# A change to a kernel

A Trainium2 kernel in Tile. Each change is traced through the code before it is run; then its result is given, and at the end why.

## The inputs

From the reference program:

~~~python
kernel_name = 'mk_adj_ffn_d2_adj_256_032f1b'
~~~

The reference program's inputs, by name, type and shape:

~~~text
x: float32 [128, 64, 256]
adj: int32 [128, 64, 64]
L0_gnn_W: float32 [256, 256]
L0_gnn_a: float32 [512, 1]
L0_ffn_router_w: float32 [8, 256]
L0_ffn_w1: float32 [8, 256, 256]
L0_ffn_b1: float32 [8, 256]
L0_ffn_w2: float32 [8, 256, 256]
L0_ffn_b2: float32 [8, 256]
L1_gnn_W: float32 [256, 256]
L1_gnn_a: float32 [512, 1]
L1_ffn_Wg: float32 [256, 8]
L1_ffn_bg: float32 [8]
L1_ffn_bias: float32 [8]
L1_ffn_W1: float32 [8, 256, 512]
L1_ffn_b1: float32 [8, 512]
L1_ffn_W2: float32 [8, 512, 256]
L1_ffn_b2: float32 [8, 256]
~~~

## The kernel

This version passes the check below.

~~~python
from contextlib import ExitStack
import concourse.bass as bass
import concourse.tile as tile
from concourse import mybir
from concourse.masks import make_identity, make_upper_triangular
from concourse._compat import with_exitstack
F32 = mybir.dt.float32
I32 = mybir.dt.int32
AF = mybir.ActivationFunctionType
ALU = mybir.AluOpType
AX = mybir.AxisListType
SP = mybir.EngineType.SP
ORDERED = {SP, mybir.EngineType.PE, mybir.EngineType.DVE, mybir.EngineType.Activation}
P = 128
NG = 64
D = 256
KD = D // P
E = 8
TT = 4
TB = TT * P
NEG_BIG = 9000000000000000.0
LN_EPS = 1e-5
ALPHA = 0.2
SL = 256
ST = SL // P
ROW = [D + 2, D + 4]
META = D
@with_exitstack
def adj_ffn_kernel(
    ctx: ExitStack,
    tc: tile.TileContext,
    x: bass.AP,
    adj: bass.AP,
    gnn_w: list,
    gnn_a: list,
    router: list,
    w1: list,
    b1: list,
    w2: list,
    b2: list,
    bg: bass.AP,
    gbias: bass.AP,
    out: bass.AP,
):
    nc = tc.nc
    N = x.shape[0]
    NT = N // P
    NB = N // TB
    CUT = NB // 2 + 1
    CAP = N + 2 * SL
    SB = 2 * TB // SL
    FIRST = 3
    LAG = 2
    SR = SB * LAG
    SF = SR + E - 1
    KS = (2 * LAG + 2) * SB // 2
    HC = [w.shape[2] // P for w in w1]
    O2 = [KD * h * P for h in HC]
    OB2 = [o + h * D for o, h in zip(O2, HC)]
    OB1 = [o + D for o in OB2]
    WC = [o + h for o, h in zip(OB1, HC)]
    const = ctx.enter_context(tc.tile_pool(name="const", bufs=1))
    work = ctx.enter_context(tc.tile_pool(name="work", bufs=3))
    small = ctx.enter_context(tc.tile_pool(name="small", bufs=2))
    slot = ctx.enter_context(tc.tile_pool(name="slot", bufs=2))
    ps_c = ctx.enter_context(tc.tile_pool(name="ps_c", bufs=2, space=bass.MemoryType.PSUM))
    ps_s = ctx.enter_context(tc.tile_pool(name="ps_s", bufs=1, space=bass.MemoryType.PSUM))
    x_t = x.rearrange("(b t p) d -> b p t d", t=TT, p=P)
    adj_t = adj.rearrange("(b t p) j -> b p t j", t=TT, p=P)
    out_t = out.rearrange("(b t p) d -> b p t d", t=TT, p=P)
    def dram(name, shape):
        return nc.dram_tensor(name, shape, F32, kind="Internal").ap()
    lists = [dram(f"lists{l}", (E * CAP + E * SL, ROW[l])) for l in range(2)]
    bcat = [dram(f"bcat{l}", (E, P, D + HC[l])) for l in range(2)]
    mid = dram("mid", (N, D))
    res = [dram(f"res{i}", (2 * N, D)) for i in range(2)]
    mid_t = mid.rearrange("(b t p) d -> b p t d", t=TT, p=P)
    res_t = [r.rearrange("(b t p k) d -> b p t (k d)", t=TT, p=P, k=2) for r in res]
    sums_t = [mid_t, out_t]
    def part(b):
        return int(b >= CUT)
    ctx.enter_context(tc.manual_schedule(engines=ORDERED))
    ident = const.tile([P, P], F32, name="ident")
    make_identity(nc, ident)
    imod = const.tile([P, NG], F32, name="imod")
    nc.gpsimd.tensor_tensor(imod, ident[:, 0:NG], ident[:, NG : 2 * NG], ALU.add)
    same = const.tile([P, P], F32, name="same")
    nc.gpsimd.memset(same, 0.0)
    for g in range(2):
        r = slice(g * NG, (g + 1) * NG)
        nc.gpsimd.memset(same[r, r], 1.0)
    nhalf = const.tile([P, TT], F32, name="nhalf")
    nc.gpsimd.memset(nhalf, -0.5)
    before = const.tile([P, P], F32, name="before")
    make_upper_triangular(nc, before, 1.0, diag=False)
    ones = const.tile([P, P], F32, name="ones")
    nc.gpsimd.memset(ones, 1.0)
    order = const.tile([P, E], F32, name="order")
    eidx = const.tile([P, 2 * E + 1], F32, name="eidx")
    start = const.tile([P, E], F32, name="start")
    upto = const.tile([P, E, E], F32, name="upto")
    nc.gpsimd.memset(upto, 0.0)
    for e in range(E):
        nc.gpsimd.memset(order[:, e : e + 1], float(E - e))
        nc.gpsimd.memset(start[:, e : e + 1], float(e * CAP))
        nc.gpsimd.memset(upto[:, e, 0 : e + 1], 1.0)
    for e in range(2 * E + 1):
        nc.gpsimd.memset(eidx[:, e : e + 1], float(e))
    pad = const.tile([P, ST, ROW[1]], F32, name="pad")
    nc.gpsimd.memset(pad, 0.0)
    nc.gpsimd.memset(pad[:, :, META : META + 1], float(2 * N))
    nc.gpsimd.memset(pad[:, :, META + 1 : META + 2], -1.0)
    pT_bd = [const.tile([P, TT, P], F32, name=f"pT_bd{i}") for i in range(3)]
    for t in pT_bd:
        nc.gpsimd.memset(t, 0.0)
    gw, av = [], []
    def load_gw(l):
        gw.append(const.tile([P, KD, D + 2], F32, name=f"gw{l}"))
        av.append(const.tile([P, KD, 2], F32, name=f"av{l}"))
        nc.sync.dma_start(
            out=gw[l][:, :, 0:D], in_=gnn_w[l].rearrange("(k p) f -> p k f", p=P)
        )
        nc.sync.dma_start(out=av[l], in_=gnn_a[l])
    def make_gw(l):
        wt = work.tile([P, KD, D], F32, tag="xt", name=f"wt{l}", bufs=2)
        for o in range(KD):
            pt = ps_c.tile([P, D], F32, tag="a", name=f"pwt{l}_{o}")
            for k in range(KD):
                nc.tensor.transpose(
                    pt[:, k * P : (k + 1) * P], gw[l][:, k, o * P : (o + 1) * P], ident
                )
            nc.scalar.copy(wt[:, o, :], pt)
        for k in range(KD):
            pa = ps_c.tile([P, 2], F32, tag="a", name=f"pa{l}_{k}")
            for o in range(KD):
                nc.tensor.matmul(
                    pa,
                    lhsT=wt[:, o, k * P : (k + 1) * P],
                    rhs=av[l][:, o, :],
                    start=(o == 0),
                    stop=(o == KD - 1),
                )
            nc.scalar.copy(gw[l][:, k, D : D + 2], pa)
    rw = [const.tile([P, KD, E], F32, name=f"rw{l}") for l in range(2)]
    gb2 = const.tile([P, 2, E], F32, name="gb2")
    def load_router():
        for l in range(2):
            nc.sync.dma_start(out=rw[l], in_=router[l].rearrange("(k p) e -> p k e", p=P))
        nc.sync.dma_start(out=gb2[:, 0, :], in_=bg.partition_broadcast(P))
        nc.sync.dma_start(out=gb2[:, 1, :], in_=gbias.partition_broadcast(P))
    def counted(name, shape, pattern, base, mult):
        ti = work.tile(shape, I32, tag="ee", name=f"{name}_i")
        nc.gpsimd.iota(ti, pattern=pattern, base=base, channel_multiplier=mult)
        t = const.tile(shape, F32, name=name)
        nc.vector.tensor_copy(t, ti)
        return t
    def gather_biases(l):
        tb = work.tile([P, E, D + HC[l]], F32, tag="yb", name=f"tb{l}", bufs=2)
        nc.sync.dma_start(
            out=tb[:, :, 0:D],
            in_=b2[l].rearrange("e d -> (e d)").partition_broadcast(P).rearrange(
                "p (e d) -> p e d", e=E
            ),
        )
        nc.sync.dma_start(out=tb[:, :, D : D + HC[l]], in_=b1[l])
        if l == 0:
            nc.vector.tensor_scalar(tb[:, :, 0:D], tb[:, :, 0:D], -2.0, None, ALU.add)
        return tb
    def put_biases(l, tb):
        nc.sync.dma_start(out=bcat[l].rearrange("e p d -> p e d"), in_=tb)
    def ln_stats(xb, name):
        st = small.tile([P, TT, 6], F32, tag="st", name=f"st_{name}")
        mv = small.tile([P, TT, 2], F32, tag="mv", name=f"mv_{name}", bufs=4)
        for t in range(TT):
            nc.vector.bn_stats(st[:, t, :], xb[:, t, :])
            nc.vector.bn_aggr(mv[:, t, :], st[:, t, :])
        ve = small.tile([P, TT], F32, tag="ve", name=f"ve_{name}")
        nc.vector.tensor_scalar(ve, mv[:, :, 1], LN_EPS, None, ALU.add)
        rs = small.tile([P, TT], F32, tag="rs", name=f"rs_{name}", bufs=4)
        nc.gpsimd.tensor_tensor(rs, ve, nhalf, ALU.pow)
        return mv, rs
    def ln_apply(xb, stats, outs, name):
        mv, rs = stats
        nb = small.tile([P, TT], F32, tag="nb", name=f"nb_{name}", bufs=4)
        nc.vector.scalar_tensor_tensor(nb, mv[:, :, 0], -1.0, rs, ALU.mult, ALU.mult)
        for t in range(TT):
            nc.scalar.activation(
                outs(t), xb[:, t, :], AF.Identity, bias=nb[:, t : t + 1], scale=rs[:, t : t + 1]
            )
        return nb
    def transposed(src, tag, ptag, name, both):
        xt = work.tile([P, KD, TB], F32, tag=tag, name=f"xt_{name}", bufs=2)
        for k in range(KD):
            pt = ps_c.tile([P, TB], F32, tag=ptag, name=f"pt_{name}_{k}")
            for t in range(TT):
                nc.tensor.transpose(
                    pt[:, t * P : (t + 1) * P], src[:, t, k * P : (k + 1) * P], ident
                )
            if k % 2 == 0 and not both:
                nc.vector.tensor_copy(xt[:, k, :], pt)
            else:
                nc.scalar.copy(xt[:, k, :], pt)
        return xt
    def attend(l, b, blk):
        name = f"g{l}_{b}"
        xs, yb, ai = blk["in"]
        for i in range(2):
            for t in range(TT * l * i // 2, TT * l * (i + 1) // 2):
                for k in range(2):
                    nc.vector.scalar_tensor_tensor(
                        xs[:, t, :],
                        yb[:, t, k * D : (k + 1) * D],
                        cs[:, b * TT + t, k : k + 1],
                        xs[:, t, :],
                        ALU.mult,
                        ALU.add,
                    )
            yield
        stats = ln_stats(xs, name)
        m = work.tile([P, TT, NG], F32, tag="cap", name=f"cap_{name}")
        nc.gpsimd.tensor_scalar(m, ai, 0.0, -NEG_BIG, ALU.is_le, ALU.mult)
        yield
        xn = work.tile([P, TT, D], F32, tag="xn", name=f"xn_{name}", bufs=2)
        ln_apply(xs, stats, lambda t: xn[:, t, :], name)
        yield
        xt = transposed(xn, "xt", "a", name, l == 0 and b < FIRST)
        yield
        wh = work.tile([P, TT, D + 2], F32, tag="wh", name=f"wh_{name}")
        for t in range(TT):
            pw = ps_c.tile([P, D + 2], F32, tag="a", name=f"pw_{name}_{t}")
            for k in range(KD):
                nc.tensor.matmul(
                    pw,
                    lhsT=xt[:, k, t * P : (t + 1) * P],
                    rhs=gw[l][:, k, :],
                    start=(k == 0),
                    stop=(k == KD - 1),
                )
            nc.scalar.copy(wh[:, t, :], pw)
        yield
        sm2 = work.tile([P, TT, NG], F32, tag="sm2", name=f"sm2_{name}")
        nc.vector.tensor_tensor(
            sm2,
            imod.unsqueeze(1).to_broadcast([P, TT, NG]),
            wh[:, :, D + 1 : D + 2].to_broadcast([P, TT, NG]),
            ALU.mult,
        )
        yield
        pe = ps_c.tile([P, TT, NG], F32, tag="a", name=f"pe_{name}")
        nc.tensor.matmul(pe, lhsT=same, rhs=sm2, start=True, stop=False)
        nc.tensor.matmul(
            pe,
            lhsT=ident,
            rhs=wh[:, :, D : D + 1].to_broadcast([P, TT, NG]),
            start=False,
            stop=True,
        )
        ee = work.tile([P, TT, NG], F32, tag="ee", name=f"ee_{name}")
        if l == 1:
            nc.scalar.copy(ee, pe)
            nc.vector.scalar_tensor_tensor(ee, ee, ALPHA, ee, ALU.mult, ALU.max)
            nc.vector.tensor_tensor(ee, ee, m, ALU.add)
        else:
            nc.vector.tensor_tensor(ee, pe, m, ALU.add)
        mx = small.tile([P, TT], F32, tag="emx", name=f"emx_{name}")
        nc.vector.tensor_reduce(mx, ee, AX.X, ALU.max, negate=True)
        sm = small.tile([P, TT], F32, tag="esm", name=f"esm_{name}")
        for t in range(TT):
            nc.scalar.activation(
                ee[:, t, :], ee[:, t, :], AF.Exp, bias=mx[:, t : t + 1],
                accum_out=sm[:, t : t + 1],
            )
        yield
        rc = small.tile([P, TT], F32, tag="erc", name=f"erc_{name}")
        nc.vector.reciprocal(rc, sm)
        nc.vector.tensor_tensor(ee, ee, rc.unsqueeze(2).to_broadcast([P, TT, NG]), ALU.mult)
        yield
        pp = ps_c.tile([NG, TT, P], F32, tag="a", name=f"pp_{name}")
        for t in range(TT):
            nc.tensor.transpose(pp[:, t, :], ee[:, t, :], ident)
        pT = pT_bd[(NB * l + b) % 3]
        nc.vector.tensor_copy(pT[0:NG, :, 0:NG], pp[:, :, 0:NG])
        nc.scalar.copy(pT[NG:P, :, NG:P], pp[:, :, NG:P])
        yield
        po, ex = [], []
        for h in range(TT // 2):
            po.append(ps_c.tile([P, 2, D], F32, tag="a", name=f"po_{name}_{h}"))
            for j in range(2):
                nc.tensor.matmul(
                    po[h][:, j, :],
                    lhsT=pT[:, 2 * h + j, :],
                    rhs=wh[:, 2 * h + j, 0:D],
                    start=True,
                    stop=True,
                )
            ex.append(work.tile([P, 2, D], F32, tag="ex", name=f"ex_{name}_{h}"))
            nc.scalar.activation(ex[h], po[h], AF.Exp)
        yield
        xb = work.tile([P, TT, D], F32, tag="xb", name=f"xb_{name}")
        blk["xb"] = xb
        rs = [slice(2 * h, 2 * h + 2) for h in range(TT // 2)]
        for h, r in enumerate(rs):
            nc.vector.scalar_tensor_tensor(xb[:, r, :], po[h], 0.0, xs[:, r, :], ALU.max, ALU.add)
        yield
        for h, r in enumerate(rs):
            nc.vector.scalar_tensor_tensor(
                xb[:, r, :], ex[h], 1.0, xb[:, r, :], ALU.min, ALU.add
            )
    def largest(lg, name):
        mx = small.tile([P, TT], F32, tag="mx", name=f"mx_{name}", bufs=4)
        nc.vector.tensor_reduce(mx, lg, AX.X, ALU.max)
        eq = small.tile([P, TT, E], F32, tag="eq", name=f"eq_{name}")
        nc.vector.tensor_tensor(
            eq, lg, mx.unsqueeze(2).to_broadcast([P, TT, E]), ALU.is_equal
        )
        nc.vector.tensor_tensor(
            eq, eq, order.unsqueeze(1).to_broadcast([P, TT, E]), ALU.mult
        )
        mo = small.tile([P, TT], F32, tag="mo", name=f"mo_{name}", bufs=4)
        nc.vector.tensor_reduce(mo, eq, AX.X, ALU.max)
        oh = small.tile([P, TT, E], F32, tag="oh", name=f"oh_{name}", bufs=4)
        nc.vector.tensor_tensor(
            oh, eq, mo.unsqueeze(2).to_broadcast([P, TT, E]), ALU.is_equal
        )
        return mx, mo, oh
    cs = const.tile([P, NT, 2], F32, name="cs")
    base = [start, start]
    done = [None, None]
    written = [[], []]
    filled = [[], []]
    summed = []
    def unordered(group, ins, keep=()):
        tc.declare_no_dep(
            ins.ins, group=group, keep=[i.ins for i in keep], reason="different rows"
        )
        tc.add_to_no_dep_group(group, ins.ins)
    def route(l, b, blk):
        name = f"r{l}_{b}"
        xb = blk["xb"]
        stats = ln_stats(xb, name)
        yield
        tn = work.tile([P, TT, ROW[1]], F32, tag="tn", name=f"tn_{name}")
        nb = ln_apply(xb, stats, lambda t: tn[:, t, 0:D], name)
        if l == 0:
            rs1 = small.tile([P, TT], F32, tag="rs1", name=f"rs1_{name}")
            nc.vector.tensor_scalar(rs1, stats[1], 1.0, None, ALU.add)
        yield
        tT = transposed(tn, "tT", "r", name, l == 0 and b < FIRST)
        yield
        pl = ps_c.tile([P, TT, E], F32, tag="r", name=f"pl_{name}")
        for t in range(TT):
            for k in range(KD):
                nc.tensor.matmul(
                    pl[:, t, :],
                    lhsT=tT[:, k, t * P : (t + 1) * P],
                    rhs=rw[l][:, k, :],
                    start=(k == 0),
                    stop=(k == KD - 1),
                )
        lg = small.tile([P, TT, E], F32, tag="lg", name=f"lg_{name}")
        if l == 0:
            nc.vector.tensor_copy(lg, pl)
        else:
            nc.vector.tensor_tensor(lg, pl, gb2[:, 0:1, :].to_broadcast([P, TT, E]), ALU.add)
            nc.vector.tensor_tensor(lg, lg, gb2[:, 1:2, :].to_broadcast([P, TT, E]), ALU.add)
        m1, o1, oh1 = largest(lg, f"{name}a")
        if l == 0:
            for t in range(TT):
                nc.scalar.activation(
                    xb[:, t, :], xb[:, t, :], AF.Identity, bias=nb[:, t : t + 1],
                    scale=rs1[:, t : t + 1],
                )
        ins = nc.gpsimd.dma_start(out=sums_t[l][b], in_=xb)
        if l == 1:
            unordered("sums", ins)
            summed.append(ins)
        yield
        l2 = small.tile([P, TT, E], F32, tag="l2", name=f"l2_{name}")
        nc.vector.scalar_tensor_tensor(l2, oh1, -1e30, lg, ALU.mult, ALU.add)
        m2, o2, oh2 = largest(l2, f"{name}b")
        mm = small.tile([P, TT, E], F32, tag="mm", name=f"mm_{name}")
        nc.vector.tensor_tensor(mm, oh1, oh2, ALU.add)
        q = small.tile([P, TT], F32, tag="q", name=f"q_{name}")
        nc.vector.tensor_tensor(q, m2, m1, ALU.subtract)
        yield
        nc.scalar.activation(q, q, AF.Exp)
        yield
        r = slice(b * TT, (b + 1) * TT)
        c1 = small.tile([P, TT], F32, tag="c1", name=f"c1_{name}")
        nc.vector.tensor_scalar(c1, q, 1.0, None, ALU.add)
        nc.vector.tensor_scalar(
            tn[:, :, META + 1 : META + 2], o1.unsqueeze(2), -1.0, float(E), ALU.mult, ALU.add
        )
        if l == 0:
            nc.vector.tensor_copy(tn[:, :, META : META + 1], token2[:, r].unsqueeze(2))
            w1st, w2nd, less = cs[:, r, 0:1], cs[:, r, 1:2], 0.0
        else:
            nc.vector.tensor_copy(tn[:, :, META : META + 1], token[:, r].unsqueeze(2))
            w1st, w2nd, less = tn[:, :, META + 2 : META + 3], tn[:, :, META + 3 : META + 4], 1.0
        nc.vector.reciprocal(w1st, c1.unsqueeze(2))
        nc.vector.scalar_tensor_tensor(
            w2nd, q.unsqueeze(2), less, w1st, ALU.subtract, ALU.mult
        )
        yield
        pn = ps_c.tile([P, 2, TT * E], F32, tag="r", name=f"pn_{name}")
        mf = mm.rearrange("p t e -> p (t e)")
        nc.tensor.matmul(pn[:, 0, :], lhsT=before, rhs=mf, start=True, stop=True)
        nc.tensor.matmul(pn[:, 1, :], lhsT=ones, rhs=mf, start=True, stop=True)
        at = small.tile([P, TT + 1, E], F32, tag="at", name=f"at_{name}", bufs=3)
        nc.vector.tensor_copy(at[:, 0, :], base[l])
        for t in range(TT):
            nc.vector.tensor_tensor(
                at[:, t + 1, :], at[:, t, :], pn[:, 1, t * E : (t + 1) * E], ALU.add
            )
        base[l] = at[:, TT, :]
        ps = small.tile([P, TT, E], F32, tag="ps", name=f"ps_{name}")
        nc.vector.tensor_tensor(
            ps, pn[:, 0, :].rearrange("p (t e) -> p t e", e=E), at[:, 0:TT, :], ALU.add
        )
        pos = small.tile([P, 2, TT], F32, tag="pos", name=f"pos_{name}")
        for k, oh in enumerate((oh1, oh2)):
            nc.vector.tensor_tensor(oh, oh, ps, ALU.mult)
            nc.vector.tensor_reduce(pos[:, k, :], oh, AX.X, ALU.add)
        ix = small.tile([P, 2, TT], I32, tag="ix", name=f"ix_{name}")
        nc.vector.tensor_copy(ix, pos)
        yield
        wr = []
        for t in range(TT):
            for k in range(2):
                ins = nc.gpsimd.indirect_dma_start(
                    out=lists[l],
                    out_offset=bass.IndirectOffsetOnAxis(ap=ix[:, k, t : t + 1], axis=0),
                    in_=tn[:, t, 0 : ROW[l]],
                    in_offset=None,
                )
                unordered(f"lists{l}", ins, keep=filled[l])
                wr.append(ins)
        written[l].append(wr)
        yield
        if b - (CUT if b >= CUT and l == 0 else 0) >= LAG:
            slots.take(l, b, SB, plan(l, f"p{l}_{b}", SB))
        if b == NB - 1 or (l == 0 and b == CUT - 1):
            bi = small.tile([P, E], I32, tag="bi", name=f"bi{l}_{b}")
            nc.vector.tensor_copy(bi, base[l])
            yield
            for e in range(0, E, 2):
                fill_up(l, bi, range(e, e + 2))
                yield
            slots.take(l, b, SF, rests(l, f"p{l}_{b}r"), True)
    def fill_up(l, bi, es):
        wr = []
        for e in es:
            r = nc.values_load(
                bi[0:1, e : e + 1], engines=[SP], min_val=0, max_val=E * CAP - SL,
                skip_runtime_bounds_check_because="a list ends within its room",
            )
            ins = nc.sync.dma_start(
                out=lists[l][bass.ds(r, SL), :].rearrange("(t p) d -> p t d", p=P),
                in_=pad[:, :, 0 : ROW[l]],
            )
            unordered(f"lists{l}", ins)
            wr.append(ins)
        written[l].append(wr)
        filled[l].extend(wr)
    def waiting(lf, name):
        gt = small.tile([P, E, KS], F32, tag="gt", name=f"gt_{name}")
        nc.vector.tensor_tensor(
            gt,
            lf.unsqueeze(2).to_broadcast([P, E, KS]),
            steps.unsqueeze(1).to_broadcast([P, E, KS]),
            ALU.is_gt,
        )
        ns = small.tile([P, E], F32, tag="ns", name=f"ns_{name}", bufs=3)
        nc.vector.tensor_reduce(ns, gt, AX.X, ALU.add)
        return ns
    def summed_up(out, ns, name):
        cu = small.tile([P, E, E], F32, tag="cu", name=f"cu_{name}")
        nc.vector.tensor_tensor(cu, upto, ns.unsqueeze(1).to_broadcast([P, E, E]), ALU.mult)
        nc.vector.tensor_reduce(out, cu, AX.X, ALU.add)
    def took(l, ns, name):
        du = small.tile([P, E + 1], F32, tag="du", name=f"du2_{name}", bufs=3)
        nc.vector.tensor_copy(du[:, E : E + 1], done[l][:, E : E + 1])
        nc.vector.tensor_tensor(du[:, 0:E], done[l][:, 0:E], ns, ALU.add)
        done[l] = du
    def plan(l, name, n):
        if done[l] is None:
            du = small.tile([P, E + 1], F32, tag="du", name=f"du_{name}", bufs=3)
            nc.vector.tensor_scalar(du, eidx[:, 0 : E + 1], float(CAP // SL), None, ALU.mult)
            done[l] = du
        lf = small.tile([P, E], F32, tag="lf", name=f"lf_{name}")
        nc.vector.scalar_tensor_tensor(lf, done[l][:, 0:E], -float(SL), base[l], ALU.mult, ALU.add)
        nc.vector.tensor_scalar(lf, lf, float(SL - 1), None, ALU.subtract)
        ns = waiting(lf, name)
        cum = small.tile([P, E], F32, tag="cum", name=f"cum_{name}")
        summed_up(cum, ns, name)
        ge = small.tile([P, n, E], F32, tag="ge", name=f"ge_{name}")
        nc.vector.tensor_tensor(
            ge,
            cum.unsqueeze(1).to_broadcast([P, n, E]),
            snum[:, 0:n].unsqueeze(2).to_broadcast([P, n, E]),
            ALU.is_le,
        )
        es = small.tile([P, SF], F32, tag="es", name=f"es_{name}", bufs=5)
        nc.vector.tensor_reduce(es[:, 0:n], ge, AX.X, ALU.add)
        pv = small.tile([P, E], F32, tag="pv", name=f"pv_{name}")
        nc.vector.tensor_tensor(pv, cum, ns, ALU.subtract)
        w = small.tile([P, E], F32, tag="w", name=f"w_{name}")
        nc.vector.tensor_tensor(w, done[l][:, 0:E], pv, ALU.subtract)
        nc.vector.tensor_tensor(
            ge,
            eidx[:, 0:E].unsqueeze(1).to_broadcast([P, n, E]),
            es[:, 0:n].unsqueeze(2).to_broadcast([P, n, E]),
            ALU.is_equal,
        )
        nc.vector.tensor_tensor(ge, ge, w.unsqueeze(1).to_broadcast([P, n, E]), ALU.mult)
        us = small.tile([P, SF], F32, tag="us", name=f"us_{name}")
        nc.vector.tensor_reduce(us[:, 0:n], ge, AX.X, ALU.add)
        tab = small.tile([P, 2, SF], I32, tag="tab", name=f"tab_{name}", bufs=5)
        nc.vector.tensor_tensor(tab[:, 0, 0:n], us[:, 0:n], snum[:, 0:n], ALU.add)
        nc.vector.tensor_scalar(tab[:, 1, 0:n], es[:, 0:n], float(E - 1), None, ALU.min)
        tk = small.tile([P, E], F32, tag="tk", name=f"tk_{name}")
        nc.vector.tensor_scalar(tk, pv, -1.0, float(n), ALU.mult, ALU.add)
        nc.vector.scalar_tensor_tensor(tk, tk, 0.0, ns, ALU.max, ALU.min)
        took(l, tk, name)
        return es, tab, sum(written[l], [])
    def rests(l, name):
        lf = small.tile([P, E], F32, tag="lf", name=f"lf_{name}")
        nc.vector.scalar_tensor_tensor(lf, done[l][:, 0:E], -float(SL), base[l], ALU.mult, ALU.add)
        ns = waiting(lf, name)
        nc.vector.tensor_scalar(lf, lf, float(P), None, ALU.subtract)
        pairs = waiting(lf, f"{name}p")
        cc = small.tile([P, 2 * E], F32, tag="cc", name=f"cc_{name}", bufs=1)
        nc.vector.tensor_scalar(cc[:, 0:E], pairs, 2.0, None, ALU.mult)
        nc.vector.tensor_tensor(cc[:, E : 2 * E], ns, pairs, ALU.subtract)
        cum = small.tile([P, 2 * E], F32, tag="cum2", name=f"cum_{name}", bufs=1)
        summed_up(cum[:, 0:E], cc[:, 0:E], f"{name}p")
        summed_up(cum[:, E : 2 * E], cc[:, E : 2 * E], name)
        nc.vector.tensor_scalar(
            cum[:, E : 2 * E], cum[:, E : 2 * E], cum[:, E - 1 : E], None, ALU.add
        )
        np_ = small.tile([P, 1], F32, tag="np", name=f"np_{name}", bufs=1)
        nc.vector.tensor_scalar(np_, cum[:, E - 1 : E], 0.5, None, ALU.mult)
        at = small.tile([P, SF], F32, tag="hat", name=f"hat_{name}", bufs=1)
        nc.vector.scalar_tensor_tensor(at, sful, np_, snum, ALU.min, ALU.add)
        ge = work.tile([P, SF, 2 * E + 1], F32, tag="ee", name=f"ge_{name}")
        nc.vector.tensor_tensor(
            ge[:, :, 0 : 2 * E],
            cum.unsqueeze(1).to_broadcast([P, SF, 2 * E]),
            at.unsqueeze(2).to_broadcast([P, SF, 2 * E]),
            ALU.is_le,
        )
        vs = small.tile([P, SF], F32, tag="vs", name=f"vs_{name}", bufs=1)
        nc.vector.tensor_reduce(vs, ge[:, :, 0 : 2 * E], AX.X, ALU.add)
        w = small.tile([P, 2 * E + 1], F32, tag="w2", name=f"w_{name}", bufs=1)
        nc.vector.tensor_tensor(w[:, 0 : 2 * E], cc, cum, ALU.subtract)
        for i in range(2):
            wi = w[:, i * E : (i + 1) * E]
            nc.vector.scalar_tensor_tensor(wi, done[l][:, 0:E], 2.0, wi, ALU.mult, ALU.add)
        nc.vector.tensor_tensor(w[:, E : 2 * E], w[:, E : 2 * E], cc[:, 0:E], ALU.add)
        nc.vector.tensor_scalar(
            w[:, 2 * E : 2 * E + 1], done[l][:, E : E + 1], 2.0, -2.0 * SR, ALU.mult, ALU.add
        )
        nc.vector.tensor_tensor(
            ge,
            eidx.unsqueeze(1).to_broadcast([P, SF, 2 * E + 1]),
            vs.unsqueeze(2).to_broadcast([P, SF, 2 * E + 1]),
            ALU.is_equal,
        )
        nc.vector.tensor_tensor(
            ge, ge, w.unsqueeze(1).to_broadcast([P, SF, 2 * E + 1]), ALU.mult
        )
        us = small.tile([P, SF], F32, tag="us", name=f"us_{name}")
        nc.vector.tensor_reduce(us, ge, AX.X, ALU.add)
        tab = small.tile([P, 2, SF], I32, tag="tab", name=f"tab_{name}", bufs=5)
        nc.vector.tensor_tensor(tab[:, 0, :], us, at, ALU.add)
        es = small.tile([P, SF], F32, tag="es", name=f"es_{name}", bufs=5)
        nc.vector.tensor_scalar(es, vs, float(E), -float(E), ALU.is_ge, ALU.mult)
        nc.vector.tensor_tensor(es, es, vs, ALU.add)
        nc.vector.tensor_scalar(tab[:, 1, :], es, float(E - 1), None, ALU.min)
        took(l, ns, name)
        bu = small.tile([P, E], F32, tag="bu", name=f"bu_{name}")
        nc.vector.tensor_scalar(bu, done[l][:, 0:E], float(SL), None, ALU.mult)
        base[l] = bu
        return es, tab, sum(written[l], [])
    def fetch(sl, name):
        l, rows = sl["l"], P if sl["rest"] else SL
        xg = slot.tile([P, ST, ROW[1]], F32, tag="xg", name=f"xg_{name}", bufs=8)
        for s, r in sl["of"]:
            n = (r.stop - r.start) * P
            u = nc.values_load(
                sl["tab"][0:1, 0, s : s + 1], engines=[SP], min_val=0,
                max_val=(E * CAP + E * SL - n) // rows,
                skip_runtime_bounds_check_because="the plan's places are within the lists",
            )
            ins = nc.sync.dma_start(
                out=xg[:, r, 0 : ROW[l]],
                in_=lists[l][bass.ds(u * rows, n), :].rearrange("(t p) d -> p t d", p=P),
            )
            unordered(f"lists{l}", ins, keep=sl["filled"])
        return xg
    class Slots:
        def __init__(self):
            self.all = []
            self.need = []
            self.nf = self.nw = self.nx = self.nh = self.ny = 0
            self.limit = 0
            self.ready = None
            self.last = []
        def take(self, l, b, n, plan, rest=False):
            es, tab, ins = plan
            slots = [[(s, slice(0, ST))] for s in range(SR if rest else n)]
            if rest:
                for i, s in enumerate(range(SR, n, ST)):
                    of = [(s + t, slice(t, t + 1)) for t in range(min(ST, n - s))]
                    slots.insert(2 * i + 1 if s + ST <= n else len(slots), of)
            for of in slots:
                self.all.append(
                    {"l": l, "of": of, "es": es, "tab": tab, "filled": ins, "wc": [],
                     "part": part(b), "sums": list(summed), "rest": rest,
                     "st": of[-1][1].stop}
                )
                self.need.extend((len(self.all) - 1, s) for s, _ in of)
        def fetch(self):
            self.limit = self.nf
            while self.nf < min(len(self.all), self.ny + 8):
                sl = self.all[self.nf]
                sl["xg"] = fetch(sl, f"s{self.nf}")
                self.nf += 1
        def weights(self):
            k, s = self.need[self.nw]
            sl = self.all[k]
            l = sl["l"]
            e = nc.values_load(
                sl["tab"][0:1, 1, s : s + 1], engines=[SP], min_val=0, max_val=E - 1,
                skip_runtime_bounds_check_because="the plan's experts are below E",
            )
            wc = slot.tile([P, WC[l]], F32, tag="wc", name=f"wc_s{self.nw}", bufs=4)
            self.nw += 1
            nc.sync.dma_start(
                out=wc[:, 0 : O2[l]].rearrange("p (k f) -> p k f", k=KD),
                in_=w1[l][bass.ds(e, 1), :, :].rearrange("o (k p) f -> p (o k) f", p=P),
            )
            nc.sync.dma_start(
                out=wc[:, O2[l] : OB2[l]].rearrange("p (k f) -> p k f", k=HC[l]),
                in_=w2[l][bass.ds(e, 1), :, :].rearrange("o (k p) f -> p (o k) f", p=P),
            )
            nc.sync.dma_start(
                out=wc[:, OB2[l] : WC[l]],
                in_=bcat[l][bass.ds(e, 1), :, :].rearrange("o p f -> (o p) f"),
            )
            sl["wc"].append(wc)
        def ahead(self):
            used = sum(len(sl["of"]) for sl in self.all[: self.ny])
            while self.nw < min(used + 4, len(self.need)):
                self.weights()
        def x(self):
            k = self.nx
            if k == min(self.limit, self.nf) or k > self.nh + 1:
                return
            self.nx += 1
            sl = self.all[k]
            self.ahead()
            xg = sl["xg"]
            px = ps_s.tile([P, KD, SL], F32, tag="px", name=f"px_s{k}")
            st, rest, whole = sl["st"], sl["rest"], len(sl["of"]) == 1
            for c in range(KD):
                for t in range(st):
                    nc.tensor.transpose(
                        px[:, c, t * P : (t + 1) * P], xg[:, t, c * P : (c + 1) * P], ident
                    )
            xT = slot.tile([P, KD, SL], F32, tag="xT", name=f"xT_s{k}")
            nc.vector.tensor_copy(xT[:, :, 0 : st * P], px[:, :, 0 : st * P])
            sl["xT"] = xT
            to = slot.tile([P, ST], I32, tag="to", name=f"to_s{k}", bufs=8)
            sl["to"] = to[:, 0:st]
            at, first, s = xg[:, 0:st, META], xg[:, 0:st, META + 1], sl["of"][0][0]
            if whole:
                ne, by = first, sl["es"][:, s : s + 1]
            else:
                ne, by = slot.tile([P, ST], F32, tag="ne", name=f"ne_s{k}"), 0.0
                nc.vector.tensor_tensor(ne, first, sl["es"][:, s : s + ST], ALU.not_equal)
            if sl["l"] == 0:
                nc.vector.scalar_tensor_tensor(sl["to"], ne, by, at, ALU.not_equal, ALU.add)
                return
            if rest:
                sl["place"] = place[:, 0:st] if whole else place[:, 0:1].to_broadcast([P, ST])
                free = slot.tile([P, ST], F32, tag="free", name=f"free_s{k}")
                nc.vector.tensor_tensor(free[:, 0:st], at, sl["place"], ALU.subtract)
                le = slot.tile([P, ST, SL], F32, tag="le", name=f"le_s{k}", bufs=1)
                for _, r in sl["of"]:
                    n = (r.stop - r.start) * P
                    for t in range(r.start, r.stop):
                        nc.vector.tensor_scalar(
                            le[:, t, 0:n], places[:, 0:n], free[:, t : t + 1], None, ALU.is_ge
                        )
                sl["le"] = le
            else:
                nc.vector.tensor_copy(sl["to"], at)
            cf = slot.tile([P, ST], F32, tag="cf", name=f"cf_s{k}", bufs=6)
            sl["cf"] = cf
            nc.vector.scalar_tensor_tensor(
                cf[:, 0:st], ne, by, xg[:, 0:st, META + 3], ALU.not_equal, ALU.mult
            )
            nc.vector.tensor_tensor(cf[:, 0:st], cf[:, 0:st], xg[:, 0:st, META + 2], ALU.add)
        def spare(self, k):
            sl = self.all[k]
            st = sl["st"]
            at = sl["xg"][:, 0:st, META]
            le = sl["le"]
            pu = ps_c.tile([P, ST], F32, tag="r", name=f"pu_s{k}")
            for _, r in sl["of"]:
                for u in range(r.start, r.stop):
                    c = (u - r.start) * P
                    for t in range(r.start, r.stop):
                        nc.tensor.matmul(
                            pu[:, u : u + 1],
                            lhsT=le[:, t, c : c + P],
                            rhs=ones[:, 0:1],
                            start=(t == r.start),
                            stop=(t == r.stop - 1),
                        )
            ix = slot.tile([P, ST], F32, tag="ix", name=f"ix_s{k}")
            ix = ix[:, 0:st]
            nc.vector.scalar_tensor_tensor(ix, sl["place"], -2.0 * N, pu[:, 0:st], ALU.add, ALU.add)
            nc.vector.scalar_tensor_tensor(ix, at, 2.0 * N, ix, ALU.is_equal, ALU.mult)
            nc.vector.tensor_tensor(sl["to"], ix, at, ALU.add)
        def h(self):
            k = self.nh
            self.weighted()
            if k == self.nx or k == self.ny + 2:
                return
            self.nh += 1
            sl = self.all[k]
            l = sl["l"]
            wc, xT = sl["wc"], sl["xT"]
            hT = slot.tile([P, HC[l], SL], F32, tag="hT", name=f"hT_s{k}")
            for f in range(0, HC[l], 2):
                ph = ps_s.tile([P, 2, SL], F32, tag="ph", name=f"ph_s{k}_{f}", bufs=2)
                cols = [slice(r.start * P, r.stop * P) for _, r in sl["of"]]
                for j in range(2):
                    for w, r in zip(wc, cols):
                        for c in range(KD):
                            o = c * HC[l] * P + (f + j) * P
                            nc.tensor.matmul(
                                ph[:, j, r],
                                lhsT=w[:, o : o + P],
                                rhs=xT[:, c, r],
                                start=(c == 0),
                                stop=(c == KD - 1),
                            )
                for j in range(2):
                    for w, r in zip(wc, cols):
                        nc.scalar.activation(
                            hT[:, f + j, r], ph[:, j, r], AF.Gelu if l == 0 else AF.Relu,
                            bias=w[:, OB1[l] + f + j : OB1[l] + f + j + 1],
                        )
            sl["hT"] = hT
            if l == 1 and sl["rest"]:
                self.spare(k)
        def y(self):
            k = self.ny
            self.weighted()
            if k == self.nh:
                return
            self.ny += 1
            sl = self.all[k]
            l = sl["l"]
            wc, hT = sl["wc"], sl["hT"]
            py = ps_s.tile([P, ST, D], F32, tag="py", name=f"py_s{k}")
            ys = slot.tile([P, ST, D], F32, tag="ys", name=f"ys_s{k}", bufs=4)
            for w, (_, r) in zip(wc, sl["of"]):
                for t in range(r.start, r.stop):
                    for f in range(HC[l]):
                        nc.tensor.matmul(
                            py[:, t, :],
                            lhsT=hT[:, f, t * P : (t + 1) * P],
                            rhs=w[:, O2[l] + f * D : O2[l] + (f + 1) * D],
                            start=(f == 0),
                            stop=(f == HC[l] - 1),
                        )
                nc.vector.tensor_tensor(
                    ys[:, r, :],
                    py[:, r, :],
                    w[:, OB2[l] : OB1[l]].unsqueeze(1).to_broadcast([P, r.stop - r.start, D]),
                    ALU.add,
                )
            sl["ys"] = ys
            for t in range(sl["st"]):
                if l == 0:
                    ins = nc.gpsimd.indirect_dma_start(
                        out=res[sl["part"]],
                        out_offset=self.row(sl, t),
                        in_=ys[:, t, :],
                        in_offset=None,
                        bounds_check=2 * N - 1,
                        oob_is_err=False,
                    )
                    unordered(f"res{sl['part']}", ins)
            if l == 1:
                self.ready = k
            self.ahead()
        def row(self, sl, t):
            return bass.IndirectOffsetOnAxis(ap=sl["to"][:, t : t + 1], axis=0)
        def weighted(self):
            k = self.ready
            if k is None:
                return
            self.ready = None
            sl = self.all[k]
            ys, cf = sl["ys"], sl["cf"]
            now = []
            for t in range(sl["st"]):
                nc.scalar.activation(
                    ys[:, t, :], ys[:, t, :], AF.Identity, scale=cf[:, t : t + 1]
                )
                ins = nc.gpsimd.indirect_dma_start(
                    out=out,
                    out_offset=self.row(sl, t),
                    in_=ys[:, t, :],
                    in_offset=None,
                    compute_op=ALU.add,
                )
                both = now if len(sl["of"]) > 1 else []
                unordered("sums", ins, keep=self.last + sl["sums"] + both)
                now.append(ins)
            self.last = now
    def load_block(l, b, first=None):
        tag, bufs = ("yb", 2) if l == 0 and b == FIRST else ("xs", 3)
        xs = work.tile([P, TT, D], F32, tag=tag, name=f"xs{l}_{b}", bufs=bufs)
        yb = None
        nc.sync.dma_start(out=xs, in_=(mid_t if l else x_t)[b])
        if first:
            first()
        if l:
            yb = work.tile([P, TT, 2 * D], F32, tag="yb", name=f"yb{l}_{b}", bufs=2)
            nc.sync.dma_start(out=yb, in_=res_t[part(b)][b])
        ai = work.tile([P, TT, NG], I32, tag="adj", name=f"adj{l}_{b}")
        nc.sync.dma_start(out=ai, in_=adj_t[b])
        return xs, yb, ai
    def rest_of_lists(l):
        for e in range(E):
            r = E * CAP + e * SL
            nc.sync.dma_start(
                out=lists[l][r : r + SL, :].rearrange("(t p) d -> p t d", p=P),
                in_=pad[:, :, 0 : ROW[l]],
            )
    slots = Slots()
    blks = [{"l": l, "b": b} for l in range(2) for b in range(NB)]
    def there(i):
        return 0 <= i < len(blks) and blks[i]
    def load(i, first=None):
        if there(i):
            k = blks[i]
            if k["l"]:
                assert all(s["l"] or s["part"] != part(k["b"]) for s in slots.all[slots.ny :])
            k["in"] = load_block(k["l"], k["b"], first)
            k["a"] = attend(k["l"], k["b"], k)
    def a(i, n=1):
        if there(i):
            for _ in range(n):
                next(blks[i]["a"], None)
    def r(i, n=1):
        if there(i):
            k = blks[i]
            if "r" not in k:
                k["r"] = route(k["l"], k["b"], k)
            for _ in range(n):
                next(k["r"], None)
    h, y, x = slots.h, slots.y, slots.x
    load(0, lambda: load_gw(0))
    load(1)
    load(2)
    load_router()
    load(FIRST)
    a(0, 3)
    make_gw(0)
    a(0)
    a(1, 3)
    token2 = counted("token2", [P, NT], [[2 * P, NT]], 0, 2)
    token = counted("token", [P, NT], [[P, NT]], 0, 1)
    place = counted("place", [P, ST], [[P, ST]], 0, 1)
    att = lambda b: [(a, b, 2)] + [(a, b)] * 8 + [(a, b, 2), (a, b)]
    chains = [
        (0, att(0)[3:] + [(r, 0)] * 10),
        (1, att(1)[2:] + [(r, 1)] * 10),
        (2, att(2) + [(r, 2)] * 9),
        (8, att(3) + [(r, 3)] * 2),
        (12, [(a, 4, 2), (a, 4), (a, 4)]),
    ]
    turn = 0
    while any(c for _, c in chains):
        for first, chain in chains:
            if turn >= first and chain:
                stage, *what = chain.pop(0)
                stage(*what)
        if turn == 2:
            places = counted("places", [P, SL], [[1, SL]], 0, 0)
            steps = counted("steps", [P, KS], [[SL, KS]], 0, 0)
            snum = counted("snum", [P, SF], [[1, SF]], 0, 0)
            sful = const.tile([P, SF], F32, name="sful")
            nc.vector.tensor_scalar(sful, snum, float(SR), None, ALU.min)
            tb = gather_biases(0)
        if turn == 5:
            put_biases(0, tb)
            load_gw(1)
            tb = gather_biases(1)
            put_biases(1, tb)
        if turn in (6, 8):
            load(4 + (turn - 6) // 2)
        if turn == 11:
            make_gw(1)
            for l in range(2):
                rest_of_lists(l)
        turn += 1
    r(2, 2)
    slots.fetch()
    slots.ahead()
    for t in range(FIRST, len(blks)):
        n = t + 1
        more = slots.nf - slots.ny > SB or len(slots.all) - slots.ny > SB
        if t + 3 != NB:
            load(t + 3)
        a(n)
        h()
        x()
        a(n)
        r(t - 1)
        a(n)
        h()
        r(t)
        slots.fetch()
        if more:
            x()
        a(n)
        r(t)
        early = n < len(blks) and blks[n]["l"] == 1
        if t + 2 != NB:
            a(t + 2)
        if early:
            a(n)
        y()
        r(t - 1)
        if t + 2 != NB:
            a(t + 2)
        if not early:
            a(n)
        (h if more else x)()
        r(t)
        a(n)
        y()
        r(t - 1)
        a(t + 2, 1 + 2 * (t + 2 == NB))
        if more:
            x()
        a(n)
        r(t)
        x()
        h()
        r(t - 1)
        a(n)
        if more:
            y()
        x()
        r(t - 1)
        a(n)
        h()
        r(n)
        y()
        a(t + 2)
        r(t - 1)
        r(t)
        r(t)
        y()
        slots.fetch()
        x()
        r(n)
        r(t)
        if t + 3 == NB:
            load(t + 3)
    r(len(blks) - 1)
    slots.fetch()
    h()
    x()
    while slots.ny < len(slots.all):
        h()
        x()
        y()
        r(len(blks) - 1)
        slots.fetch()
    slots.weighted()
def kernel(**inputs):
    import numpy as _np
    import concourse.bacc as _bacc
    from concourse.bass_utils import run_bass_kernel_spmd as _run
    a = {n: _np.ascontiguousarray(v) for n, v in inputs.items()}
    def laid(v):
        return _np.ascontiguousarray(v)
    def scores(v):
        return laid(v.reshape(2, KD, P).transpose(2, 1, 0))
    def hidden(v):
        return laid(v.reshape(E, -1, P).transpose(2, 0, 1))
    nc = _bacc.Bacc("TRN2", target_bir_lowering=False, num_devices=1)
    arrays = {}
    def given(name, v):
        arrays[f"in_{name}_dram"] = v
        return nc.dram_tensor(
            f"in_{name}_dram", v.shape, mybir.dt.from_np(v.dtype), kind="ExternalInput"
        ).ap()
    n, g, d = a["x"].shape
    args = [
        given("x", a["x"].reshape(n * g, d)),
        given("adj", a["adj"].reshape(n * g, g)),
        [given(f"gnn_w{l}", a[f"L{l}_gnn_W"]) for l in range(2)],
        [given(f"gnn_a{l}", scores(a[f"L{l}_gnn_a"])) for l in range(2)],
        [given("router0", laid(a["L0_ffn_router_w"].T)), given("router1", a["L1_ffn_Wg"])],
        [given("w1_0", a["L0_ffn_w1"]), given("w1_1", a["L1_ffn_W1"])],
        [given("b1_0", hidden(a["L0_ffn_b1"])), given("b1_1", hidden(a["L1_ffn_b1"]))],
        [given("w2_0", a["L0_ffn_w2"]), given("w2_1", a["L1_ffn_W2"])],
        [given("b2_0", a["L0_ffn_b2"]), given("b2_1", a["L1_ffn_b2"])],
        given("bg", a["L1_ffn_bg"]),
        given("bias", a["L1_ffn_bias"]),
    ]
    out = nc.dram_tensor("out_dram", (n * g, d), F32, kind="ExternalOutput").ap()
    with tile.TileContext(nc) as tc:
        adj_ffn_kernel(tc, *args, out)
    r = _run(nc, [arrays], core_ids=[0])
    return r.results[0]["out_dram"].reshape(n, g, d)
~~~

## The check

Each version is built for the chip and then run in the instruction-level simulator with its race detector on. The run must end, and the outputs must be finite and agree with the reference within bounds. A version can fail by a data race, a semaphore race, a deadlock, NaN or inf, wrong values, a read of memory that it has not written, or a refusal by the build. The simulator fills memory that was never written with NaN and refuses most reads of bytes that still belong to an earlier tile. Tile gives a tile its slot at its first write; tiles of one tag take their slots in the order in which the code first writes them, while other ready work may be reordered; a deadlock over slots is found when the kernel is built. The race detector takes semaphore waits and drains, with what follows from them, as order. Queue order serves between TensorE's matmuls and transposes, except in the row-tile case below; on another engine it does not order a compute instruction's write after an earlier compute instruction's read, whatever the distance. It also counts as data races, when nothing orders them, two engines on one PSUM bank and 32-partition quadrant, reads included; two matmuls from different row tiles of one tiling mode into one bank and quadrant; and two Pool instructions in which different Q7 cores both read or both write the same 16 partitions, the cores being counted from each operand's start partition. A wait on an engine's compute instruction covers its earlier compute instructions. Most reads of SBUF or PSUM bytes last written under another tensor's name are refused, padding included.

## Change 1, to the kernel above

~~~diff
--- before.py
+++ after.py
@@ -443,10 +443,10 @@
             bi = small.tile([P, E], I32, tag="bi", name=f"bi{l}_{b}")
             nc.vector.tensor_copy(bi, base[l])
             yield
-            for e in range(0, E, 2):
+            for e, at in zip(range(0, E, 2), rests(l, f"p{l}_{b}r")):
                 fill_up(l, bi, range(e, e + 2))
                 yield
-            slots.take(l, b, SF, rests(l, f"p{l}_{b}r"), True)
+            slots.take(l, b, SF, (*at, sum(written[l], [])), True)
     def fill_up(l, bi, es):
         wr = []
         for e in es:
@@ -532,6 +532,7 @@
         cc = small.tile([P, 2 * E], F32, tag="cc", name=f"cc_{name}", bufs=1)
         nc.vector.tensor_scalar(cc[:, 0:E], pairs, 2.0, None, ALU.mult)
         nc.vector.tensor_tensor(cc[:, E : 2 * E], ns, pairs, ALU.subtract)
+        yield
         cum = small.tile([P, 2 * E], F32, tag="cum2", name=f"cum_{name}", bufs=1)
         summed_up(cum[:, 0:E], cc[:, 0:E], f"{name}p")
         summed_up(cum[:, E : 2 * E], cc[:, E : 2 * E], name)
@@ -551,6 +552,7 @@
         )
         vs = small.tile([P, SF], F32, tag="vs", name=f"vs_{name}", bufs=1)
         nc.vector.tensor_reduce(vs, ge[:, :, 0 : 2 * E], AX.X, ALU.add)
+        yield
         w = small.tile([P, 2 * E + 1], F32, tag="w2", name=f"w_{name}", bufs=1)
         nc.vector.tensor_tensor(w[:, 0 : 2 * E], cc, cum, ALU.subtract)
         for i in range(2):
@@ -581,7 +583,7 @@
         bu = small.tile([P, E], F32, tag="bu", name=f"bu_{name}")
         nc.vector.tensor_scalar(bu, done[l][:, 0:E], float(SL), None, ALU.mult)
         base[l] = bu
-        return es, tab, sum(written[l], [])
+        yield es, tab
     def fetch(sl, name):
         l, rows = sl["l"], P if sl["rest"] else SL
         xg = slot.tile([P, ST, ROW[1]], F32, tag="xg", name=f"xg_{name}", bufs=8)
@@ -612,7 +614,8 @@
             if rest:
                 for i, s in enumerate(range(SR, n, ST)):
                     of = [(s + t, slice(t, t + 1)) for t in range(min(ST, n - s))]
-                    slots.insert(2 * i + 1 if s + ST <= n else len(slots), of)
+                    k = (ST + 1) * i + ST if l == 0 else 2 * i + 1 if len(of) > 1 else len(slots)
+                    slots.insert(k, of)
             for of in slots:
                 self.all.append(
                     {"l": l, "of": of, "es": es, "tab": tab, "filled": ins, "wc": [],
~~~

### Trace

1. The hunks, in order.
   - Hunk 1 (`route`): the fill loop becomes `zip(range(0, E, 2), rests(...))`, and `take` receives `(*at, sum(written[l], []))`. It touches `lists[l]`, `written`, `filled`, `bi`.
   - Hunk 2 (`rests`): a bare `yield` after `cc`; `ns`, `cc` live across it.
   - Hunk 3: a bare `yield` after `vs`; `cum`, `at`, `ge` (work tag "ee", bufs=3), `vs` live across it.
   - Hunk 4: `return es, tab, ...` becomes `yield es, tab`.
   - Hunk 5 (`Slots.take`): the insert position of half-slot entries changes for l == 0.

2. Hunk 5 first, since it is arithmetic. SL=256 gives ST=2. TB=512 gives SB=2*512/256=4, SR=8, SF=15. The half entries start at s=8, 10, 12, 14, so `of` has lengths 2, 2, 2, 1. For l=0, k=3i+2 gives 2, 5, 8, 11 into lists of length 8, 9, 10, 11; all are valid, the last an append. For l=1, `len(of) > 1` agrees with `s + ST <= n` (14+2 > 15), so the positions are 1, 3, 5, end, as before. `need` is built from the final order, so weights follow. This only permutes the layer-0 slots; their scatter rows come from the list entries, not from slot order. Closed.

3. Do tiles held over the new yields run out of slots? `lf` and `gt` are finished before the first yield. `ns` (bufs=3) has only `ns` and `pairs` from this call until `took`, unless another `plan` runs between; after b=CUT-1 the next plan for l=0 needs `b - CUT >= LAG`, three blocks later. `cc`, `cum2`, `hat`, `vs` have bufs=1, but only one `rests` is live. `ge` holds one of three "ee" slots while `attend` writes one "ee" tile per block; only a step or two of `route` separates its first write from its last read. No cycle shows here.

4. Do `base` and `done` hold the right values? `bi` is copied from `base[l]` before the loop. The third advance of `rests` runs `took(l, ns, name)` and `base[l] = bu`. Formerly both came after four fill steps; now they come on the third, so the next block's `nc.vector.tensor_copy(at[:, 0, :], base[l])` is no worse placed. The loop name `at` shadows the earlier tile, but `base[l] = at[:, TT, :]` had already taken its view, and `ps` is already computed. Closed.

5. How many trips does the zip make? `range(0, E, 2)` with E=8 offers 0, 2, 4, 6. The whole of `rests` is printed, and its yields are: after `cc`, after `vs`, and `yield es, tab`. That is three.
   - Trip 1: e=0, at=None, `fill_up` for experts 0, 1.
   - Trip 2: e=2, at=None, experts 2, 3.
   - Trip 3: e=4, at=(es, tab), experts 4, 5.
   - Trip 4: the range gives 6, then the generator resumes past its last yield and ends. The zip stops; the body does not run.
   `at` stays (es, tab), so the `take` call unpacks cleanly and nothing is refused in Python. `fill_up` for experts 6 and 7 is never traced, in either layer nor at either layer-0 cut.

6. Does anything else write those rows? `fill_up` writes SL pad rows at `bi[0:1, e : e + 1]`, the end of a list. `rest_of_lists` writes only from `E * CAP + e * SL` on, past all lists. The scatters in `route` write only routed tokens' positions. At the first cut `base[l] = bu` rounds up to done*256, so the second part of layer 0 skips the gap as well. The rows behind the ends of lists 6 and 7 have no writer.

7. Are they read? `waiting` counts any remainder above 0 as a slot; one above 128 is read as 256 rows, otherwise as 128. `fetch` loads all of them: `in_=lists[l][bass.ds(u * rows, n), :]`. Unless the counts of both experts are multiples of 128 at each cut, the tail comes from Internal DRAM never written, which the simulator fills with NaN. Counts come from routing, so such multiples are not to be expected.

8. What follows: `xg` holds NaN in its feature columns and in META. The transposes into `px`, the copy to `xT` and the first matmul in `h` all carry it. `sl["to"]` is also formed from NaN META before conversion to I32. Only the missing pad row (zeros, index 2N) would have made this harmless.

9. Ranking: the missing fill is certain on every schedule and met at the first layer-0 rests slots of expert 6 or 7. The unwritten DRAM arrives as NaN through a DMA and shows on the way through the slot, so NaN is the first expected report; refusal as an unwritten read is the nearest alternative. The forecast is failure by NaN.

Verdict before the run: it produces NaN or inf (chance of passing: 3 in 100).

### Result

The version produced NaN or inf.

~~~text
NonfiniteError: lists0 has 23478 nan elements, 35.546875%
~~~

## Trying a fix

Step 5 found it: three yields against four fill ranges. The message fits step 7's fetch from `lists0`: 23478 / 258 is 91 rows, and 35.546875% of 256 rows is 91. A fourth `yield` in `rests` restores the fill of experts 6 and 7.

~~~diff
--- before.py
+++ after.py
@@ -528,4 +528,5 @@
         nc.vector.scalar_tensor_tensor(lf, done[l][:, 0:E], -float(SL), base[l], ALU.mult, ALU.add)
         ns = waiting(lf, name)
+        yield
         nc.vector.tensor_scalar(lf, lf, float(P), None, ALU.subtract)
         pairs = waiting(lf, f"{name}p")
~~~

Four yields now meet four ranges; the last trip sets `at` to `(es, tab)` and `base[l]` before the next block reads it. Only `ns` and `lf` cross the new yield, and no `plan` runs there. `ge` keeps its "ee" slot for one step, as before. What remains is a slot deadlock or an ordering fault from the reordered layer-0 slots; both look unlikely. Chance of passing: 88 in 100.

The patched version passed the check.

The pass confirms that four `yield`s for four ranges let all eight experts' lists be filled. It shows no deadlock and no ordering fault from the reordered layer-0 slots; the patched version was not run on a chip. This cures the fault, in both layers, since they share `rests`. It adds no wait of its own and gives up no part of the change. No run tested the new slot order alone.

## Why change 1 failed

The rule comes from the code: a `zip` ends with its shortest argument, so the generator must yield once for each item of `range(0, E, 2)`. Before the change a plain `for` ran all four trips, and `rests` was an ordinary call made after them.

A chip would likely be harmed: leftover DRAM bytes would serve as features and, in META, as row indices for the scatters. The failing version was not run on one.

The trace in hindsight. The forecast of the trace was right. Step 5 decided it by counting yields against range items; steps 6 and 7 then showed no other writer and a reader. The report bears out step 7: the 165 written rows of that read exceed 128, so it is a pair. It does not name the list.

Recounted, the inserts 2, 5, 8, 11 and the four half entries of step 2 hold. Step 7 is false on one point: `at` gives slot s below `SR` the value min(s, `np_`) + s, so with fewer than eight pairs a remainder of 128 or less can fall into one of the first eight slots, which `fetch` reads as 256 rows. There a count that is an odd multiple of 128 would not have been safe either. The forecast does not rest on that point.

The result settles step 9's doubt between NaN and a refused read, and shows it at `lists0` itself. What step 8 has carried through `px`, `xT` and `to` lies past that report and was not seen. Step 3's slot argument rested partly on an estimate; the patched version, with one yield more, built and passed.

To carry over. When a generator is zipped with a range to spread work over the loop's trips, count its yields, the last valued one included, against the range's items; one too few silently drops the last trip's writes.
